# A change to a kernel

A Trainium2 kernel in raw Bass. Each change is traced through the code before it is run; then its result is given, and at the end why.

## The inputs

From the reference program:

~~~python
kernel_name = 'mk_flamingo_gated_d1_seqx_r2_16b317'
~~~

The reference program's inputs, by name, type and shape:

~~~text
x: float32 [16, 256, 1024]
ctx_1024: float32 [16, 256, 512]
mask_Bx1x2048_ff1: float32 [16, 1, 1024]
mask_Bx1x1024_ff1: float32 [16, 1, 512]
g_xattn: float32 [1]
g_ffn: float32 [1]
L0_xattn_wq: float32 [256, 256]
L0_xattn_bq: float32 [256]
L0_xattn_wk: float32 [256, 256]
L0_xattn_bk: float32 [256]
L0_xattn_wv: float32 [256, 256]
L0_xattn_bv: float32 [256]
L0_xattn_wo: float32 [256, 256]
L0_xattn_bo: float32 [256]
L0_xattn_gamma: float32 [256]
L0_xattn_beta: float32 [256]
L0_ffn_w1: float32 [1024, 1024]
L0_ffn_w3: float32 [1024, 1024]
L0_ffn_w2: float32 [1024, 1024]
L0_ffn_wr: float32 [8, 1024]
~~~

## The kernel

This version passes the check below. Parts that the changes do not touch are left out, as marked.

~~~python
from contextlib import ExitStack
import concourse.bass as bass
from concourse import mybir
ALU = mybir.AluOpType
ACT = mybir.ActivationFunctionType
AX = mybir.AxisListType
F32 = mybir.dt.float32
F16 = mybir.dt.float16
I32 = mybir.dt.int32
U32 = mybir.dt.uint32
RMAX = bass.bass_isa.ReduceOp.max
P = 128
NB = 16
S = 256
T = 1024
TC = 512
HD = 32
NE = 8
CH = S // P
TT = T // P
CT = TC // P
PAIRS = NB // 2
TOK = 2 * S
FT = T // P
KT = TOK // P
GROUPS = FT + 2 * KT
STAGES = 15
EPS = 1e-5
SCORE = 1.0 / float(S // 8 ** 0.5)
XS = 1024.0
MS = 8.0
SMALL = 16 * 15
W1_MAX = 1
W1_TR = range(3, 7)
W3_MAX = (0, 1)
W3_TR = range(2, 6)
ROUTER = 6
H1S = 2.0 ** -21
H2S = 2.0 ** -26
def build(nc, a, out):
    ctx = ExitStack()
    def sb(name, shape, dt=F32):
        return ctx.enter_context(nc.sbuf_tensor(name, shape, dt))
    def sem(name):
        return ctx.enter_context(nc.semaphore(name))
    def need(eng, s, count):
        if isinstance(count, int) and count <= 0:
            return
        eng.wait_ge(s, count)
    with ctx:
# ... lines 51 to 53 left out
        w1f, w3f = (w[:, :, :, :].rearrange("p k a t -> p (k a t)").bitcast(F32) for w in (w1b, w3b))
        w1n, w3n = (w.rearrange("p (k f c) -> p k f c", k=FT, f=FT) for w in (w1f, w3f))
# ... lines 56 to 100 left out
        mv2 = sb("mv2", [P, 2, 2])
        mvc = sb("mvc", [P, 8, 2])
        co = sb("co", [P, 4, 2])
        co2 = sb("co2", [P, 4, 2])
        coc = sb("coc", [P, 5, 8])
        dg = sb("dg", [P, CH, HD])
        dr = sb("dr", [P, 3, CH])
        gcol = sb("gcol", [P, 2, CH])
        tg = sb("tg", [P, 2])
        wmx = sb("wmx", [P, FT])
        sc = sb("sc", [P, 3, 4])
        fs = sb("fs", [P, 4])
        lg = sb("lg", [P, KT, 2 * NE])
        lgs = sb("lgs", [P, KT, NE])
        top = sb("top", [P, KT, 8])
        topi = sb("topi", [P, KT, 8], U32)
        topf = sb("topf", [P, KT, 2])
        spare = sb("spare", [P, 1])
        gd = sb("gd", [P, 4, KT])
# ... lines 120 to 124 left out
        wrs = x_hi[0:NE, 0].rearrange("p c t -> p (c t)").bitcast(F32)
        out8 = x_lo[0:NE, 0].rearrange("p c t -> p (c t)").bitcast(F32)
        bank = [ctx.enter_context(nc.psum_tensor(f"bank{n}", [P, 512], F32)) for n in range(8)]
        att = bank[0:4]
        fbk = bank[4:6]
        rbk, abk = bank[6], bank[7]
        wbk = bank[4:8]
        x_in = [sem(f"x_in{b}") for b in range(2)]
        out_done = [sem(f"out_done{b}") for b in range(2)]
        names = """y_in mrow_in w1_in w3_in small_in
            ident_set s_zero sc_zero w_part w_max w_all w_clamp w_bits w_scale w_tr w_hi w_lo wr_tr wr_hi wr_lo
            ws_stat ws_mv ws_var ws_rstd ws_coef ws_norm ws_tr ws_copy
            mask_tr mask_copy mask_sq tg_set gcol_set bias_set fs_part fs_set
            mcur_set ln1_stat ln1_mv ln1_var ln1_rstd ln1_coef xs_ready xhi_ready xlo_ready mtmp_step xpre_ready
            qk_mm qk_evac q_ready sc_mm sm_copy sm_max sm_sub sm_exp sm_sum sm_rec s_ready
            t1_mm t1_evac mt_mm mt_hi mt_lo cb_mm cb_evac
            ub_part ub_ready e_mm e_xt u_ready u_stat cn_mv cn_var cn_rstd cn_mask cn_coef v_ready
            f_mm x2_ready ln2_stat ln2_mv ln2_var ln2_rstd ln2_coef xs2_ready g_mm xt_hi_set xt_lo_set
            z_mm th_ready z_used h_hi h_lo acc_mm acc_ready
# ... lines 144 to 146 left out
        sm = {n: sem(n) for n in names}
# ... lines 148 to 159 left out
        def _(sp):
            def load_x(j):
                for b in range(2):
                    need(sp, out_done[b], 16 * j)
                    need(sp, sm["xs2_ready"], 2 * j + b - 1)
                    sp.dma_start(xa[b], xd[2 * j + b]).then_inc(x_in[b], 16)
            def load_y(q):
                need(sp, sm["qk_mm"], CT * q)
                sp.dma_start(ya[:, :, :], yd[q]).then_inc(sm["y_in"], 16)
            def load_mask(q):
                need(sp, sm["xpre_ready"], q)
                sp.dma_start(mrow[:, :], a["mask"][q, 0, :].partition_broadcast(P)).then_inc(sm["mrow_in"], 16)
            def store(j):
                for b in range(2):
                    q = 2 * j + b
                    need(sp, sm["x2_ready"], 4 * q + 4)
                    sp.dma_start(od[q], xa[b]).then_inc(out_done[b], 16)
            def pair(j, last=False):
                load_x(j)
                for q in (2 * j + 1,) if last else (2 * j + 1, 2 * j + 2):
                    load_y(q)
                    load_mask(q)
                store(j)
            load_x(0)
            for q in (0, 1, 2):
                load_y(q)
                load_mask(q)
            store(0)
            with sp.Fori(0, PAIRS - 2) as i:
                pair(i + 1)
            pair(PAIRS - 1, last=True)
            for b in range(2):
                sp.wait_ge(out_done[b], 16 * PAIRS)
            sp.wait_ge(sm["g_mm"], 4 * NB)
            sp.dma_start(w2st, a["w2"].rearrange("(f p) d -> p f d", p=P)).then_inc(sm["w2_in"], 16)
            sp.dma_start(wrs, out[0, 0:NE, :]).then_inc(sm["row_in"], 16)
            sp.wait_ge(sm["fin_ready"], 2)
            sp.dma_start(out[0, 0:NE, :], out8).then_inc(sm["fin_out"], 16)
            sp.wait_ge(sm["fin_out"], 16)
        @block.gpsimd
        def _(pool):
            pool.memset(ident[:, :], 0.0)
            pool.memset(nhalf[:, :], -0.5)
            pool.memset(minus[:, :], -1.0)
            pool.memset(sc[:, :, :], 0.0).then_inc(sm["sc_zero"], 1)
            pool.memset(sblk[:, :, :, :], 0.0)
            pool.memset(acc[:, :, :], 0.0).then_inc(sm["acc_ready"], 1)
            pool.memset(bv_b[:, :, :], 1.0)
            pool.iota(iot[:, :], pattern=[[1, NE]], base=0, channel_multiplier=0,
                      allow_small_or_imprecise_dtypes=True).then_inc(sm["s_zero"], 1)
            pool.wait_ge(sm["s_zero"], 1)
            pool.affine_select(out=ident[:, :], in_=ident[:, :], compare_op=ALU.not_equal, fill=1.0,
                               base=0, pattern=[[-1, P]], channel_multiplier=1).then_inc(sm["ident_set"], 1)
            def coefs(q, mvt, cot, n, eps, scale, what, used, mask=None):
# ... lines 214 to 229 left out
                pool.tensor_tensor(cot[:, 3, 0:n], cot[:, 1, 0:n], cot[:, 2, 0:n], ALU.mult).then_inc(s_coef, 1)
            def largest(n, k):
                pool.wait_ge(sm["w_max"], n + 1)
                pool.partition_all_reduce(sc[:, k, 1:2], sc[:, k, 0:1], P, RMAX).then_inc(sm["w_all"], 1)
            def ln1(q):
                coefs(q, mv, co, CH, EPS, XS, "ln1", (sm["xs_ready"], q))
            def attention(j, s):
                b, q = s % 2, 2 * j + s % 2
                if s in (0, 1):
                    ln1(q)
                if s in (2, 3):
                    pool.wait_ge(sm["xhi_ready"], q + 1)
                    pool.tensor_tensor(x_lo[:, b], xs[b], x_hi[:, b], ALU.subtract).then_inc(sm["xlo_ready"], 1)
                if s in (4, 5):
                    for n in range(4):
                        c, h = n // 2, slice(TC * (n % 2), TC * (n % 2) + TC)
                        if n == 0:
                            pool.wait_ge(sm["mrow_in"], 16 * (q + 1))
                            pool.wait_ge(sm["gcol_set"], 1)
                            need(pool, sm["xpre_ready"], q)
                        else:
                            pool.wait_ge(sm["mtmp_step"], 7 * q + 2 * n)
                        pool.tensor_tensor(mtmp[:, :], mrow[:, h], gcol[:, 1, c:c + 1].broadcast_to([P, TC]), ALU.mult)\
                            .then_inc(sm["mtmp_step"], 1)
                        pool.wait_ge(sm["mtmp_step"], 7 * q + 2 * n + 1)
                        pool.tensor_tensor(xa[b][:, c, h], xa[b][:, c, h], mtmp[:, :], ALU.add)\
                            .then_inc(sm["mtmp_step" if n < 3 else "xpre_ready"], 1)
                if s in (7, 8):
                    b, q = s - 7, 2 * j + s - 7
                    coefs(q, mvc, coc, TT, EPS * XS * XS, 1.0, "cn", (sm["v_ready"], TT * q), m1c[:, b, :])
                if s in (10, 11):
                    q = 2 * j + s - 10
                    coefs(q, mv2, co2, CH, EPS, XS, "ln2", (sm["xs2_ready"], q))
            ln1(0)
            ln1(1)
            coefs(0, mvc, coc, 8, EPS, 1.0, "ws", None)
            largest(0, 2)
            for s in range(2, STAGES):
                if s == 4:
                    largest(1, 0)
                attention(0, s)
            for s in range(STAGES):
                attention(1, s)
                if s == 0:
                    largest(2, 1)
            with pool.Fori(0, PAIRS - 2) as i:
                for s in range(STAGES):
                    attention(i + 2, s)
        @block.tensor
        def _(pe):
            def prepare():
                pe.wait_ge(sm["ident_set"], 1)
                pe.wait_ge(sm["small_in"], SMALL)
                pe.transpose(fbk[0][:, 0:P], msk, ident[:, :])
                pe.transpose(fbk[0][:, P:P + NB * CT], mskc, ident[0:NB * CT, 0:NB * CT])
                pe.transpose(fbk[0][:, 2 * P:2 * P + 6], vrow, ident[0:6, 0:6]).then_inc(sm["mask_tr"], 1)
                for d in range(FT):
                    last = pe.transpose(fbk[1][:, NE * d:NE * d + NE], wrs[:, P * d:P * d + P], ident[0:NE, 0:NE])
                last.then_inc(sm["wr_tr"], 1)
                pe.wait_ge(sm["ws_norm"], 8)
                for n in range(3):
                    for r in range(4):
                        w, o, c = (r // 2, r % 2, n) if n < 2 else (3, r % 2, r // 2)
                        last = pe.transpose(att[n][:, P * r:P * r + P], ws[:, 2 * w + o, P * c:P * c + P], ident[:, :])
                    last.then_inc(sm["ws_tr"], 1)
                pe.wait_ge(sm["ws_copy"], 3)
            def weight(i):
                src, n = (w1n, w3n)[i // 16], i % 16
                if i == 0:
                    pe.wait_ge(sm["mask_copy"], 1)
                    pe.wait_ge(sm["wr_lo"], 1)
                if n == 0:
                    pe.wait_ge(sm[("w1_in", "w3_in")[i // 16]], 16 * FT)
                need(pe, sm["w_lo"], i - 3 if i < 16 else i - 1)
                bk = wbk[i % 4] if i < 16 else wbk[2 + i % 2]
                for r in range(4):
                    last = pe.transpose(bk[:, P * r:P * r + P], src[:, n // 2, 4 * (n % 2) + r, :], ident[:, :])
                last.then_inc(sm["w_tr"], 1)
            def project(q, b, t):
                if t == 0:
                    pe.wait_ge(sm["y_in"], 16 * (q + 1))
                if b == 0:
                    need(pe, sm["xt_lo_set"], 4 * q - 3 + t)
                elif t == 2:
                    pe.wait_ge(sm["sm_copy"], q)
                for c in range(CH):
                    mm = pe.matmul(att[t][:, :], ya[:, c, P * t:P * t + P], wqk[:, c, :],
                                   start=c == 0, stop=c == CH - 1)
                mm.then_inc(sm["qk_mm"], 1)
            def scores(q, b):
                pe.wait_ge(sm["q_ready"], CT * (q + 1))
                for g in range(CH):
                    for t in range(CT):
                        mm = pe.matmul(att[2][:, P * g:P * g + P], qk[b][:, t, P * g:P * g + P],
                                       qk[b][:, t, S + P * g:S + P * g + P], start=t == 0, stop=t == CT - 1)
                mm.then_inc(sm["sc_mm"], 1)
            def out_times_scores(q, b):
                pe.wait_ge(sm["s_ready"], q + 1)
                if b == 1:
                    pe.wait_ge(sm["cb_evac"], q)
                for g in range(CH):
                    mm = pe.matmul(att[3][:, S * g:S * g + S], sblk[:, b, g, :], wo_t[:, g, :], start=True, stop=True)
                mm.then_inc(sm["t1_mm"], 1)
            def times_value(q, b):
                pe.wait_ge(sm["t1_evac"], q + 1)
                need(pe, *((sm["sm_copy"], q + 2) if b == 0 else (sm["mt_lo"], q)))
                for c in range(CH):
                    for g in range(CH):
                        mm = pe.matmul(att[2][:, S * c:S * c + S], wv_n[:, g, P * c:P * c + P], t1[:, g, :],
                                       start=g == 0, stop=g == CH - 1)
                mm.then_inc(sm["mt_mm"], 1)
                for g in range(CH):
                    mm = pe.matmul(att[3][:, 0:S], bv_b[:, g, :], t1[:, g, :], start=g == 0, stop=g == CH - 1)
                mm.then_inc(sm["cb_mm"], 1)
            def long_product(q, b, t):
                if t == 0:
                    pe.wait_ge(sm["xlo_ready"], q + 1)
                    pe.wait_ge(sm["mt_lo"], q + 1)
                if t >= 4 or b == 1:
                    need(pe, sm["u_ready"], TT * q + t - 3)
                elif t == 3:
                    pe.wait_ge(sm["cb_evac"], q + 2)
                bk = att[t % 4]
                for c in range(CH):
                    pe.transpose(bk[:, P * c:P * c + P], xs[b][:, c, P * t:P * t + P], ident[:, :])
                n = 0
                for c in range(CH):
                    for left, right in ((x_hi, m_hi), (x_hi, m_lo), (x_lo, m_hi)):
                        mm = pe.matmul(bk[:, S:2 * S], left[:, b, c, P * t:P * t + P], right[:, b, c, :],
                                       start=n == 0, stop=n == 5)
                        n += 1
                mm.then_inc(sm["e_mm"], 1)
            def attention_back(q, b, n):
                pe.wait_ge(sm["v_ready"], TT * q + 4 * (n % 2) + 4)
                if b == 1:
                    need(pe, sm["x2_ready"], 4 * q + n - 3)
                else:
                    need(pe, sm["u_ready"], TT * (q + 1) + 5 + n)
                for r in range(4):
                    mm = pe.transpose(att[n][:, P * r:P * r + P],
                                      u[b][:, 4 * (n % 2) + r, P * (n // 2):P * (n // 2) + P], ident[:, :])
                mm.then_inc(sm["f_mm"], 1)
            def tokens_transposed(q, b, n):
# ... lines 373 to 381 left out
                mm.then_inc(sm["g_mm"], 1)
            def attention(j, s, d):
                b = s % 2
                if s in (0, 2) and d % 2 == 0:
                    project(2 * j + s // 2, s // 2, d // 2)
                elif s in (1, 3) and d == 0:
                    scores(2 * j + s // 2, s // 2)
                elif s in (3, 4) and d == 4:
                    out_times_scores(2 * j + s - 3, s - 3)
                elif (s, d) in ((4, 0), (5, 2)):
                    times_value(2 * j + s - 4, s - 4)
                elif s in (7, 8):
                    b = s - 7
                    long_product(2 * j + b, b, d)
                elif s in (10, 11) and d % 2 == 0:
                    attention_back(2 * j + b, b, d // 2)
                elif s in (13, 14) and d % 2 == 0:
                    b = s - 13
                    tokens_transposed(2 * j + b, b, d // 2)
            def ffn(j, g, d):
                if g == GROUPS:
                    j, g = j + 1, 0
                bk = fbk[g % 2]
                if d == 0 and g == 0:
                    need(pe, sm["z_used"], GROUPS * j - 1)
                if d == 0 and g > 1:
                    need(pe, sm["z_used"], GROUPS * j + g - 1)
                if g < FT:
                    if g == 0 and d == 0:
                        pe.wait_ge(sm["xt_lo_set"], 8 * (j + 1))
                    f = slice(P * g, P * g + P)
                    parts = ((w1_hi[:, d, f], xt_hi[:, d, :]), (w1_hi[:, d, f], xt_lo[:, d, :]),
                             (w1_lo[:, d, f], xt_hi[:, d, :]))
                else:
                    if g == FT:
                        pe.wait_ge(sm["h_lo"], GROUPS * j + d + 1)
                    k, f = (g - FT) // 2, slice(TOK * (g % 2), TOK * (g % 2) + TOK)
                    tok = slice(P * k, P * k + P)
                    parts = ((h1_hi[:, d, tok], w3_hi[:, d, f]), (h1_hi[:, d, tok], w3_lo[:, d, f]),
                             (h1_lo[:, d, tok], w3_hi[:, d, f]))
                for n, (left, right) in enumerate(parts):
                    mm = pe.matmul(bk[:, :], left, right, start=d == 0 and n == 0, stop=d == FT - 1 and n == 2)
                if d == FT - 1:
                    mm.then_inc(sm["z_mm"], 1)
            def router(j):
                for k in range(KT):
                    for d in range(FT):
                        for n, x in enumerate((xt_hi, xt_lo)):
                            mm = pe.matmul(rbk[:, 16 * k:16 * k + 16], x[:, d, P * k:P * k + P], wr_t[:, d, :],
                                           start=d == 0 and n == 0, stop=d == FT - 1 and n == 1)
                mm.then_inc(sm["rt_mm"], 1)
# ... lines 433 to 445 left out
            def value_out(n):
                k, h = n // 2, n % 2
                if n == 0:
                    pe.wait_ge(sm["w2_in"], 16)
                need(pe, sm["w2_copy"], n - 3)
                for r in range(4):
                    mm = pe.transpose(att[n % 4][:, P * r:P * r + P], w2st[:, 4 * h + r, P * k:P * k + P], ident[:, :])
                mm.then_inc(sm["w2_tr"], 1)
            def group(j, g, ja=None, w3=False):
                for d in range(FT):
                    if w3 and g in W3_TR and d % 4 == 0:
                        for i in (0, 1):
                            weight(16 + 4 * (g - W3_TR[0]) + d // 2 + i)
                    if ja is not None:
                        attention(ja, g - 1, d)
                    ffn(j, g, d)
                if g == ROUTER:
                    if w3:
                        pe.wait_ge(sm["w_lo"], 32)
                    router(j)
                if FT < g <= GROUPS:
                    gated_sum(j, g - 1)
            def result(ks):
                for h in range(2):
                    for k in ks:
                        mm = pe.matmul(att[h][0:NE, :], acs[:, k, :], w2t[:, k, 512 * h:512 * h + 512],
                                       start=k == 0, stop=k == FT - 1)
                    if k == FT - 1:
                        mm.then_inc(sm["fin_mm"], 1)
            prepare()
            for s in range(STAGES):
                for d in range(FT):
                    attention(0, s, d)
                if s in W1_TR:
                    for i in range(4):
                        weight(4 * (s - W1_TR[0]) + i)
            pe.wait_ge(sm["w_lo"], 16)
            group(0, 0)
            for g in range(1, GROUPS + 1):
                group(0, g, 1, w3=True)
            with pe.Fori(0, PAIRS - 2) as i:
                for g in range(1, GROUPS + 1):
                    group(i + 1, g, i + 2)
            for g in range(1, GROUPS):
                group(PAIRS - 1, g)
                if g >= FT:
                    value_out(2 * (g - FT))
# ... lines 493 to 500 left out
        def _(act):
            def normed(q, b, c_, s_coef, s_done):
                act.wait_ge(s_coef, q + 1)
                for c in range(CH):
                    ins = act.activation(xs[b][:, c, :], xa[b][:, c, :], ACT.Identity,
                                         bias=c_[:, 3, c:c + 1], scale=c_[:, 2, c:c + 1])
                ins.then_inc(s_done, 1)
# ... lines 508 to 512 left out
                       (bo_b[:, :], a["bo"].partition_broadcast(P)),
                       (vrow[0:2, :], a["bv"].rearrange("(c p) -> c p", p=P)),
                       (vrow[2:4, :], a["gamma"].rearrange("(c p) -> c p", p=P)),
                       (vrow[4:6, :], a["beta"].rearrange("(c p) -> c p", p=P)),
                       (graw[:, 0:1], a["g_xattn"].partition_broadcast(P)),
                       (graw[:, 1:2], a["g_ffn"].partition_broadcast(P))]
            assert SMALL == 16 * len(smalls)
            for dst, src in smalls:
                act.dma_start(dst, src).then_inc(sm["small_in"], 16)
            for w, dst in (("w1", w1n), ("w3", w3n)):
                for k in range(FT):
                    act.dma_start(dst[:, k], a[w].rearrange("(f p) (k c) -> k p f c", p=P, c=P)[k])\
                        .then_inc(sm[w + "_in"], 16)
            for b in range(2):
                normed(b, b, co, sm["ln1_coef"], sm["xs_ready"])
            act.wait_ge(sm["small_in"], SMALL)
            act.activation(tg[:, :], graw, ACT.Tanh).then_inc(sm["tg_set"], 1)
            act.wait_ge(sm["ws_coef"], 1)
            for n in range(8):
                dst = wv_n[:, n - 4, :] if n in (4, 5) else ws[:, n, :]
                act.activation(dst, wn[:, n, :], ACT.Identity, bias=coc[:, 3, n:n + 1], scale=coc[:, 2, n:n + 1])\
                    .then_inc(sm["ws_norm"], 1)
            for n in range(3):
                act.wait_ge(sm["ws_tr"], n + 1)
                dst = wqk[:, n, :] if n < 2 else wo_t[:, :, :]
                src = att[n][:, :] if n < 2 else att[n][:, :].rearrange("p (c n) -> p c n", c=CH)
                act.activation(dst, src, ACT.Copy).then_inc(sm["ws_copy"], 1)
            act.wait_ge(sm["w_scale"], 1)
            act.wait_ge(sm["wr_tr"], 1)
            act.activation(wr_t[:, :, 0:NE], fbk[1][:, 0:FT * NE].rearrange("p (d n) -> p d n", d=FT), ACT.Copy,
                           scale=sc[:, 2, 2:3]).then_inc(sm["wr_hi"], 1)
            def weight(i):
                dst, n, k = (w1_hi, w3_hi)[i // 16], i % 16, i // 16
                if n == 0:
                    act.wait_ge(sm["w_scale"], 2 + k)
                act.wait_ge(sm["w_tr"], 2 * (i // 2) + 2)
                bk = wbk[i % 4] if i < 16 else wbk[2 + i % 2]
                act.activation(dst[:, n // 2, 512 * (n % 2):512 * (n % 2) + 512], bk[:, :], ACT.Copy,
                               scale=sc[:, k, 2:3]).then_inc(sm["w_hi"], 1)
            def attention(j, s):
                b, q = s % 2, 2 * j + s % 2
                if s in (0, 1) and not (isinstance(j, int) and j == 0):
                    normed(q, b, co, sm["ln1_coef"], sm["xs_ready"])
                if s in (0, 2):
                    b, q = s // 2, 2 * j + s // 2
                    for t in range(CT):
                        act.wait_ge(sm["qk_evac"], CT * q + t + 1)
                        act.activation(qk[b][:, t, 0:S], qk[b][:, t, 0:S], ACT.Copy, scale=mcc[:, b, t:t + 1])\
                            .then_inc(sm["q_ready"], 1)
                if s in (1, 3):
                    q = 2 * j + s // 2
                    act.wait_ge(sm["sm_sub"], q + 1)
                    act.activation(dg[:, :, :], dg[:, :, :], ACT.Exp, scale=SCORE).then_inc(sm["sm_exp"], 1)
                if s in (4, 5):
                    b, q = s - 4, 2 * j + s - 4
                    act.wait_ge(sm["mt_mm"], q + 1)
                    act.activation(m_hi[:, b], att[2][:, :].rearrange("p (c n) -> p c n", c=CH), ACT.Copy, scale=MS)\
                        .then_inc(sm["mt_hi"], 1)
                    act.wait_ge(sm["cb_mm"], q + 1)
                    act.activation(cb[:, b, :], att[3][:, 0:S], ACT.Copy, scale=XS).then_inc(sm["cb_evac"], 1)
                if s in (3, 4):
                    q = 2 * j + s - 3
                    act.wait_ge(sm["t1_mm"], q + 1)
                    act.activation(t1[:, :, :], att[3][:, :].rearrange("p (c n) -> p c n", c=CH), ACT.Copy)\
                        .then_inc(sm["t1_evac"], 1)
                if s in (4, 5):
                    for t in range(TT):
                        ins = act.activation(u[b][:, t, :], bo_b[:, :], ACT.Copy, scale=m1c[:, b, t:t + 1])
                    ins.then_inc(sm["ub_part"], 1)
                if s in (8, 9):
                    b, q = s - 8, 2 * j + s - 8
                    act.wait_ge(sm["cn_coef"], q + 1)
                    for t in range(TT):
                        act.activation(u[b][:, t, :], u[b][:, t, :], ACT.Identity, bias=coc[:, 3, t:t + 1],
                                       scale=coc[:, 2, t:t + 1]).then_inc(sm["v_ready"], 1)
                if s in (11, 12):
                    normed(2 * j + s - 11, s - 11, co2, sm["ln2_coef"], sm["xs2_ready"])
                if s in (13, 14):
                    b, q = s - 13, 2 * j + s - 13
                    for n in range(4):
                        act.wait_ge(sm["g_mm"], 4 * q + n + 1)
                        act.activation(xt_hi[:, 2 * n:2 * n + 2, S * b:S * b + S],
                                       att[n][:, :].rearrange("p (t n) -> p t n", t=2), ACT.Copy)\
                            .then_inc(sm["xt_hi_set"], 1)
            def ffn(j, g):
                first = g % GROUPS < FT
                act.wait_ge(sm["z_mm"], GROUPS * j + g + 1)
                act.activation(act_t[:, g % 2, :], fbk[g % 2][:, :], ACT.Tanh,
                               scale=fs[:, 0:1] if first else fs[:, 1:2]).then_inc(sm["th_ready"], 1)
                if FT + 2 <= g < GROUPS:
                    act.wait_ge(sm["acc_mm"], 8 * j + g - FT - 1)
                act.wait_ge(sm["z_used"], GROUPS * j + g + 1)
                act.activation(h1_hi[:, g % GROUPS, :] if first else h2_hi[:, g % 2, :], act_t[:, g % 2, :], ACT.Copy,
                               scale=H1S if first else H2S).then_inc(sm["h_hi"], 1)
            def gates(j):
                act.wait_ge(sm["rt_gap"], j + 1)
                act.activation(gd[:, 1, :], gd[:, 0, :], ACT.Exp, scale=fs[:, 2:3]).then_inc(sm["rt_exp"], 1)
            def group(j, g, ja=None, w3=False):
                split = w3 and g in W3_TR
                if split:
                    for i in (0, 1):
                        weight(16 + 4 * (g - W3_TR[0]) + i)
                if ja is not None:
                    attention(ja, g - 1)
                if split:
                    for i in (2, 3):
                        weight(16 + 4 * (g - W3_TR[0]) + i)
                if w3 and g == FT:
                    act.wait_ge(sm["fs_set"], 2)
                ffn(j, g)
                if g == ROUTER + 1:
                    gates(j)
            for s in range(STAGES):
                attention(0, s)
                if s in W1_TR:
                    for i in range(4):
                        weight(4 * (s - W1_TR[0]) + i)
            act.wait_ge(sm["fs_set"], 1)
            group(0, 0)
            for g in range(1, GROUPS + 1):
                group(0, g, 1, w3=True)
            with act.Fori(0, PAIRS - 2) as i:
                for g in range(1, GROUPS + 1):
                    group(i + 1, g, i + 2)
            for g in range(1, GROUPS):
                group(PAIRS - 1, g)
                if g >= FT:
                    for n in (2 * (g - FT), 2 * (g - FT) + 1):
                        act.wait_ge(sm["w2_tr"], n + 1)
                        at = slice(512 * (n % 2), 512 * (n % 2) + 512)
                        act.activation(w2t[:, n // 2, at], att[n % 4][:, :], ACT.Copy).then_inc(sm["w2_copy"], 1)
        @block.vector
        def _(dve):
            def carry():
                dve.memset(spare[:, :], 0.0)
            def scale_of(n, k, src, parts, axes=AX.X):
                dve.tensor_reduce(sc[0:parts, k, 0:1], src, axes, ALU.max,
                                  apply_absolute_value=True).then_inc(sm["w_max"], 1)
                dve.wait_ge(sm["w_all"], n + 1)
                dve.tensor_scalar(sc[:, k, 0:1], sc[:, k, 1:2], 1e-30, None, ALU.max).then_inc(sm["w_clamp"], 1)
                dve.wait_ge(sm["w_clamp"], n + 1)
                si = sc[:, k, :].bitcast(I32)
                dve.tensor_scalar(si[:, 0:1], si[:, 0:1], 0x7F800000, None, ALU.bitwise_and)\
                    .then_inc(sm["w_bits"], 1)
                dve.wait_ge(sm["w_bits"], n + 1)
                dve.tensor_scalar(si[:, 2:3], si[:, 0:1], -1.0, float(268 << 23), ALU.mult, ALU.add)
                dve.tensor_scalar(si[:, 3:4], si[:, 0:1], -float(14 << 23), None, ALU.add)\
                    .then_inc(sm["w_scale"], 1)
                dve.wait_ge(sm["w_scale"], n + 1)
            def prepare():
                dve.wait_ge(sm["small_in"], SMALL)
                for n in range(8):
                    ins = dve.bn_stats(bst2[:, n, :], wn[:, n, :])
                ins.then_inc(sm["ws_stat"], 1)
                dve.wait_ge(sm["ws_stat"], 1)
                for n in range(8):
                    ins = dve.bn_aggr(mvc[:, n, :], bst2[:, n, :])
                ins.then_inc(sm["ws_mv"], 1)
                dve.wait_ge(sm["mask_tr"], 1)
                dve.tensor_copy(vcol, fbk[0][:, 2 * P:2 * P + 6])
                dve.tensor_copy(mtab[:, :, 0:16], fbk[0][:, 0:P].rearrange("p (j n) -> p j n", j=PAIRS))
                dve.tensor_copy(mtab[:, :, 48:56], fbk[0][:, P:P + 64].rearrange("p (j n) -> p j n", j=PAIRS))\
                    .then_inc(sm["mask_copy"], 1)
                dve.wait_ge(sm["mask_copy"], 1)
                dve.tensor_tensor(mtab[:, :, 16:32], mtab[:, :, 0:16], mtab[:, :, 0:16], ALU.mult)
                dve.tensor_tensor(mtab[:, :, 48:56], mtab[:, :, 48:56], mtab[:, :, 48:56], ALU.mult)\
                    .then_inc(sm["mask_sq"], 1)
                dve.wait_ge(sm["mask_sq"], 1)
                dve.tensor_scalar(mtab[:, :, 32:48], mtab[:, :, 16:32], 1.0 / MS, None, ALU.mult)\
                    .then_inc(sm["mask_sq"], 1)
                dve.wait_ge(sm["mask_sq"], 2)
                dve.wait_ge(sm["tg_set"], 1)
                dve.tensor_scalar(gcol[:, :, :], vcol[:, 2:6].rearrange("p (a c) -> p a c", a=2), tg[:, 0:1], None, ALU.mult).then_inc(sm["gcol_set"], 1)
                dve.tensor_scalar(bo_b[:, :], bo_b[:, :], XS, None, ALU.mult)
                dve.wait_ge(sm["s_zero"], 1)
                for g in range(CH):
                    ins = dve.tensor_scalar(bv_b[:, g, :], bv_b[:, g, :], vcol[:, g:g + 1], None, ALU.mult)
                ins.then_inc(sm["bias_set"], 1)
                dve.wait_ge(sm["bias_set"], 1)
                dve.wait_ge(sm["sc_zero"], 1)
                scale_of(0, 2, wrs, NE)
                dve.wait_ge(sm["wr_hi"], 1)
                dve.scalar_tensor_tensor(out=wr_t[:, :, NE:2 * NE],
                                         in0=fbk[1][:, 0:FT * NE].rearrange("p (d n) -> p d n", d=FT), scalar=sc[:, 2, 2:3], in1=wr_t[:, :, 0:NE], op0=ALU.mult, op1=ALU.subtract)\
                    .then_inc(sm["wr_lo"], 1)
            def w3_part(i):
                half = slice(4 * i, 4 * i + 4)
                if i == 0:
                    dve.wait_ge(sm["w3_in"], 16 * FT)
                dve.tensor_reduce(wmx[:, half], w3n[:, half], AX.XY, ALU.max, apply_absolute_value=True)\
                    .then_inc(sm["w_part"], 1)
                if i == 1:
                    dve.wait_ge(sm["w_part"], 2)
                    scale_of(2, 1, wmx[:, :], P)
            def weight(i):
                (hi, lo), n, k = ((w1_hi, w1_lo), (w3_hi, w3_lo))[i // 16], i % 16, i // 16
                at = slice(512 * (n % 2), 512 * (n % 2) + 512)
                bk = wbk[i % 4] if i < 16 else wbk[2 + i % 2]
                dve.wait_ge(sm["w_hi"], i + 1)
                dve.scalar_tensor_tensor(out=lo[:, n // 2, at], in0=bk[:, :], scalar=sc[:, k, 2:3],
                                         in1=hi[:, n // 2, at], op0=ALU.mult, op1=ALU.subtract)\
                    .then_inc(sm["w_lo"], 1)
            def scales(k):
                if k == 0:
                    dve.tensor_scalar(fs[:, 0:1], sc[:, 0, 3:4], 2.0 ** -11, None, ALU.mult)
                    dve.tensor_scalar(fs[:, 2:3], sc[:, 2, 3:4], 1.0 / XS, None, ALU.mult).then_inc(sm["fs_set"], 1)
                else:
                    dve.tensor_scalar(fs[:, 1:2], sc[:, 0, 3:4], sc[:, 1, 3:4], 2.0 ** 9, ALU.mult, ALU.mult)\
                        .then_inc(sm["fs_part"], 1)
                    dve.wait_ge(sm["fs_part"], 1)
                    dve.tensor_scalar(fs[:, 3:4], fs[:, 1:2], tg[:, 1:2], 2.0 ** 26, ALU.mult, ALU.mult)\
                        .then_inc(sm["fs_set"], 1)
# ... lines 725 to 737 left out
            def x_high(q, b):
                dve.wait_ge(sm["xs_ready"], q + 1)
                dve.tensor_copy(x_hi[:, b], xs[b]).then_inc(sm["xhi_ready"], 1)
            def softmax(q, b):
# ... lines 742 to 746 left out
                dve.wait_ge(sm["sm_copy"], q + 1)
                dve.tensor_reduce(dr[:, 0, :], dg[:, :, :], AX.X, ALU.max).then_inc(sm["sm_max"], 1)
                dve.wait_ge(sm["sm_max"], q + 1)
                dve.tensor_tensor(dg[:, :, :], dg[:, :, :], dr[:, 0, :].unsqueeze(2).broadcast_to([P, CH, HD]),
                                  ALU.subtract).then_inc(sm["sm_sub"], 1)
                dve.wait_ge(sm["sm_exp"], q + 1)
                dve.tensor_reduce(dr[:, 1, :], dg[:, :, :], AX.X, ALU.add).then_inc(sm["sm_sum"], 1)
                dve.wait_ge(sm["sm_sum"], q + 1)
                dve.reciprocal(dr[:, 2, :], dr[:, 1, :]).then_inc(sm["sm_rec"], 1)
# ... lines 756 to 761 left out
            def bias_tiles(q, b):
                dve.wait_ge(sm["ub_part"], q + 1)
                dve.wait_ge(sm["cb_evac"], q + 1)
                for t in range(TT):
                    ins = dve.scalar_tensor_tensor(out=u[b][:, t, :], in0=cb[:, b, :], scalar=m2c[:, b, t:t + 1],
                                                   in1=u[b][:, t, :], op0=ALU.mult, op1=ALU.add)
                ins.then_inc(sm["ub_ready"], 1)
            def attention_out(q, b):
                dve.wait_ge(sm["ub_ready"], q + 1)
                def stats(t):
                    dve.wait_ge(sm["u_ready"], TT * q + t + 1)
                    dve.bn_stats(bst2[:, t, :], u[b][:, t, :]).then_inc(sm["u_stat"], 1)
# ... lines 774 to 789 left out
            def residual(q, b):
                dve.wait_ge(sm["xpre_ready"], q + 1)
                dve.wait_ge(*((sm["ln1_mv"], q + 2) if b == 0 else (sm["ln2_mv"], q)))
                def stats(n):
                    dve.wait_ge(sm["x2_ready"], 4 * q + n + 1)
                    dve.bn_stats(bst[:, n, :], xa[b][:, n // 2, TC * (n % 2):TC * (n % 2) + TC])\
                        .then_inc(sm["ln2_stat"], 1)
# ... lines 797 to 809 left out
                ins.then_inc(sm["ln2_mv"], 1)
            def attention(j, s):
                if s == 0:
                    need(dve, sm["cn_coef"], 2 * j)
                    need(dve, sm["q_ready"], 2 * CT * j)
                    dve.tensor_copy(mcur[:, :], mtab[:, j, :]).then_inc(sm["mcur_set"], 1)
                    dve.wait_ge(sm["mcur_set"], j + 1)
                first = isinstance(j, int) and j == 0
                if s in (0, 1) and not first:
                    ln1(j, s)
                if s in (0, 2):
                    b, q = s // 2, 2 * j + s // 2
                    for t in range(CT):
                        dve.wait_ge(sm["qk_mm"], CT * q + t + 1)
                        dve.tensor_tensor(qk[b][:, t, :], att[t][:, :], qkb_b[:, :], ALU.add)\
                            .then_inc(sm["qk_evac"], 1)
                if s in (1, 3):
                    softmax(2 * j + s // 2, s // 2)
                if s in (1, 2) and not first:
                    x_high(2 * j + s - 1, s - 1)
                if s in (5, 6):
                    bias_tiles(2 * j + s - 5, s - 5)
                if s in (4, 5):
                    b, q = s - 4, 2 * j + s - 4
                    dve.wait_ge(sm["mt_hi"], q + 1)
                    dve.scalar_tensor_tensor(out=m_lo[:, b], in0=att[2][:, :].rearrange("p (c n) -> p c n", c=CH), scalar=MS,
                                             in1=m_hi[:, b], op0=ALU.mult, op1=ALU.subtract).then_inc(sm["mt_lo"], 1)
                if s in (7, 8):
                    attention_out(2 * j + s - 7, s - 7)
                if s in (10, 11):
                    residual(2 * j + s - 10, s - 10)
                if s in (13, 14):
                    b, q = s - 13, 2 * j + s - 13
                    for n in range(4):
                        dve.wait_ge(sm["xt_hi_set"], 4 * q + n + 1)
                        dve.tensor_tensor(xt_lo[:, 2 * n:2 * n + 2, S * b:S * b + S],
                                          att[n][:, :].rearrange("p (t n) -> p t n", t=2),
                                          xt_hi[:, 2 * n:2 * n + 2, S * b:S * b + S], ALU.subtract)\
                            .then_inc(sm["xt_lo_set"], 1)
            def ffn(j, g):
                buf, first = act_t[:, g % 2, :], g % GROUPS < FT
                dve.wait_ge(sm["th_ready"], GROUPS * j + g + 1)
                dve.scalar_tensor_tensor(out=buf, in0=buf, scalar=1.0, in1=fbk[g % 2][:, :], op0=ALU.add, op1=ALU.mult)\
                    .then_inc(sm["z_used"], 1)
                dve.wait_ge(sm["h_hi"], GROUPS * j + g + 1)
                hi = h1_hi[:, g % GROUPS, :] if first else h2_hi[:, g % 2, :]
                lo = h1_lo[:, g % GROUPS, :] if first else h2_lo[:, g % 2, :]
                dve.scalar_tensor_tensor(out=lo, in0=buf, scalar=H1S if first else H2S, in1=hi,
                                         op0=ALU.mult, op1=ALU.subtract).then_inc(sm["h_lo"], 1)
            def top_two(j):
                dve.wait_ge(sm["rt_mm"], j + 1)
                dve.tensor_copy(lg[:, :, :], rbk[:, 0:KT * 16].rearrange("p (k n) -> p k n", k=KT))\
                    .then_inc(sm["rt_copy"], 1)
                dve.wait_ge(sm["rt_copy"], j + 1)
                dve.tensor_tensor(lgs[:, :, :], lg[:, :, 0:NE], lg[:, :, NE:2 * NE], ALU.add).then_inc(sm["rt_sum"], 1)
                dve.wait_ge(sm["rt_sum"], j + 1)
                carry()
                for k in range(KT):
                    ins = dve.max(top[:, k, :], lgs[:, k, :])
                ins.then_inc(sm["rt_max"], 1)
                dve.wait_ge(sm["rt_max"], j + 1)
                dve.tensor_tensor(gd[:, 0, :], top[:, :, 1], top[:, :, 0], ALU.subtract).then_inc(sm["rt_gap"], 1)
                for k in range(KT):
                    ins = dve.max_index(topi[:, k, :], top[:, k, :], lgs[:, k, :])
                ins.then_inc(sm["rt_idx"], 1)
                dve.wait_ge(sm["rt_idx"], j + 1)
                dve.tensor_copy(topf[:, :, :], topi[:, :, 0:2]).then_inc(sm["rt_idx2"], 1)
            def gates(j):
                dve.wait_ge(sm["rt_exp"], j + 1)
                dve.tensor_scalar(gd[:, 0, :], gd[:, 1, :], 1.0, None, ALU.add).then_inc(sm["rt_den"], 1)
                dve.wait_ge(sm["rt_den"], j + 1)
                dve.reciprocal(gd[:, 2, :], gd[:, 0, :]).then_inc(sm["rt_g1"], 1)
                dve.wait_ge(sm["rt_idx2"], j + 1)
                for n, e in enumerate((e1t, e2t)):
                    ins = dve.tensor_tensor(e[:, :, :], iot[:, :].unsqueeze(1).broadcast_to([P, KT, NE]),
                                            topf[:, :, n].unsqueeze(2).broadcast_to([P, KT, NE]), ALU.is_equal)
                ins.then_inc(sm["rt_eq"], 1)
                dve.wait_ge(sm["rt_g1"], j + 1)
                dve.tensor_tensor(gd[:, 3, :], gd[:, 1, :], gd[:, 2, :], ALU.mult).then_inc(sm["rt_g2"], 1)
                dve.wait_ge(sm["rt_eq"], j + 1)
                dve.wait_ge(sm["rt_g2"], j + 1)
                for n, e in enumerate((e1t, e2t)):
                    ins = dve.tensor_tensor(e[:, :, :], e[:, :, :], gd[:, 2 + n, :].unsqueeze(2).broadcast_to([P, KT, NE]),
                                            ALU.mult)
                ins.then_inc(sm["rt_sel"], 1)
                dve.wait_ge(sm["rt_sel"], j + 1)
                dve.tensor_tensor(e1t[:, :, :], e1t[:, :, :], e2t[:, :, :], ALU.add).then_inc(sm["rt_gate"], 1)
                dve.wait_ge(sm["rt_gate"], j + 1)
                dve.tensor_copy(gts[:, :, 0:NE], e1t[:, :, :]).then_inc(sm["gates_hi"], 1)
                dve.wait_ge(sm["gates_hi"], j + 1)
                dve.tensor_tensor(gts[:, :, NE:2 * NE], e1t[:, :, :], gts[:, :, 0:NE], ALU.subtract)\
                    .then_inc(sm["gates_ready"], 1)
            def group(j, g, ja=None, w3=False):
                split = w3 and g in W3_TR
                if g == ROUTER + 2:
                    gates(j)
                if split:
                    for i in (0, 1):
                        weight(16 + 4 * (g - W3_TR[0]) + i)
                if ja is not None:
                    attention(ja, g - 1)
                if split:
                    for i in (2, 3):
                        weight(16 + 4 * (g - W3_TR[0]) + i)
                ffn(j, g)
                if w3 and g in W3_MAX:
                    w3_part(W3_MAX.index(g))
                    if g == W3_MAX[1]:
                        scales(1)
                if g == ROUTER + 1:
                    top_two(j)
            def add_sums(j):
                dve.wait_ge(sm["acc_mm"], 8 * (j + 1))
                dve.wait_ge(sm["acc_ready"], j + 1)
                dve.tensor_tensor(acc[:, :, :], acc[:, :, :], abk[:, 0:P].rearrange("p (k n) -> p k n", k=FT),
                                  ALU.add).then_inc(sm["acc_ready"], 1)
            def last_sums(h):
                blocks = slice(4 * h, 4 * h + 4)
                dve.wait_ge(sm["acc_mm"], 8 * PAIRS - 1 + h)
                dve.wait_ge(sm["acc_ready"], PAIRS + h)
                dve.tensor_tensor(acc[:, blocks, :], acc[:, blocks, :],
                                  abk[:, 64 * h:64 * h + 64].rearrange("p (k n) -> p k n", k=4), ALU.add)\
                    .then_inc(sm["acc_ready"], 1)
                dve.wait_ge(sm["acc_ready"], PAIRS + 1 + h)
                dve.tensor_tensor(acs[:, blocks, :], acc[:, blocks, 0:NE], acc[:, blocks, NE:2 * NE], ALU.add)\
                    .then_inc(sm["acs_set"], 1)
            ln1(0, 0)
            ln1(0, 1)
            prepare()
            x_high(0, 0)
            x_high(1, 1)
            for s in range(STAGES):
                attention(0, s)
                if s == W1_MAX:
                    dve.wait_ge(sm["w1_in"], 16 * FT)
                    scale_of(1, 0, w1f, P)
                    scales(0)
                if s in W1_TR:
                    for i in range(4):
                        weight(4 * (s - W1_TR[0]) + i)
            group(0, 0, w3=True)
            for g in range(1, GROUPS + 1):
                group(0, g, 1, w3=True)
            add_sums(0)
            with dve.Fori(0, PAIRS - 2) as i:
                for g in range(1, GROUPS + 1):
                    group(i + 1, g, i + 2)
                add_sums(i + 1)
            for g in range(1, GROUPS - 1):
                group(PAIRS - 1, g)
            last_sums(0)
            ffn(PAIRS - 1, GROUPS - 1)
            last_sums(1)
            dve.wait_ge(sm["row_in"], 16)
# ... lines 964 to 969 left out
_INS = {"x": "x", "ctx": "ctx_1024", "mask": "mask_Bx1x2048_ff1", "mask_cond": "mask_Bx1x1024_ff1",
# ... lines 971 to 975 left out
def kernel(**inputs):
# ... lines 977 to 982 left out
    for short, name in _INS.items():
        v = _np.ascontiguousarray(inputs[name])
        arrays[f"in_{short}_dram"] = v
        aps[short] = nc.dram_tensor(f"in_{short}_dram", v.shape, _mybir.dt.from_np(v.dtype), kind="ExternalInput").ap()
    out = nc.dram_tensor("out_0_dram", (NB, S, T), _mybir.dt.from_np(_np.dtype("float32")), kind="ExternalOutput").ap()
# ... lines 988 to 991 left out
~~~

## The check

Each version is built for the chip and then run in the instruction-level simulator with its race detector on. The run must end, and the outputs must be finite and agree with the reference within bounds. A version can fail by a data race, a semaphore race, a deadlock, NaN or inf, wrong values, a read of memory that it has not written, or a refusal by the build. The simulator fills memory that was never written with NaN and refuses most reads of bytes that still belong to an earlier tile. The race detector takes semaphore waits and drains, with what follows from them, as order. Queue order serves between TensorE's matmuls and transposes, except in the row-tile case below; on another engine it does not order a compute instruction's write after an earlier compute instruction's read, whatever the distance. It also counts as data races, when nothing orders them, two engines on one PSUM bank and 32-partition quadrant, reads included; two matmuls from different row tiles of one tiling mode into one bank and quadrant; and two Pool instructions in which different Q7 cores both read or both write the same 16 partitions, the cores being counted from each operand's start partition. A wait on an engine's compute instruction covers its earlier compute instructions. Most reads of SBUF or PSUM bytes last written under another tensor's name are refused, padding included.

## Change 1, to the kernel above

~~~diff
--- before.py
+++ after.py
@@ -30,11 +30,9 @@
 XS = 1024.0
 MS = 8.0
 SMALL = 16 * 15
-W1_MAX = 1
 W1_TR = range(3, 7)
-W3_MAX = (0, 1)
-W3_TR = range(2, 6)
-ROUTER = 6
+W3_TR = range(4, 8)
+ROUTER = 7
 H1S = 2.0 ** -21
 H2S = 2.0 ** -26
 def build(nc, a, out):
@@ -107,7 +105,7 @@
         dr = sb("dr", [P, 3, CH])
         gcol = sb("gcol", [P, 2, CH])
         tg = sb("tg", [P, 2])
-        wmx = sb("wmx", [P, FT])
+        wmx = sb("wmx", [P, 2, FT])
         sc = sb("sc", [P, 3, 4])
         fs = sb("fs", [P, 4])
         lg = sb("lg", [P, KT, 2 * NE])
@@ -131,7 +129,7 @@
         wbk = bank[4:8]
         x_in = [sem(f"x_in{b}") for b in range(2)]
         out_done = [sem(f"out_done{b}") for b in range(2)]
-        names = """y_in mrow_in w1_in w3_in small_in
+        names = """y_in mrow_in w1a_in w1b_in w3a_in w3b_in small_in
             ident_set s_zero sc_zero w_part w_max w_all w_clamp w_bits w_scale w_tr w_hi w_lo wr_tr wr_hi wr_lo
             ws_stat ws_mv ws_var ws_rstd ws_coef ws_norm ws_tr ws_copy
             mask_tr mask_copy mask_sq tg_set gcol_set bias_set fs_part fs_set
@@ -181,7 +179,13 @@
                     load_mask(q)
                 store(j)
             load_x(0)
-            for q in (0, 1, 2):
+            load_y(0)
+            load_mask(0)
+            for w, dst in (("w1", w1n), ("w3", w3n)):
+                for k in range(FT):
+                    sp.dma_start(dst[:, k], a[w].rearrange("(f p) (k c) -> k p f c", p=P, c=P)[k])\
+                        .then_inc(sm[w + "ab"[k // 4] + "_in"], 16)
+            for q in (1, 2):
                 load_y(q)
                 load_mask(q)
             store(0)
@@ -268,13 +272,10 @@
                 if s == 4:
                     largest(1, 0)
                 attention(0, s)
-            for s in range(STAGES):
-                attention(1, s)
-                if s == 0:
-                    largest(2, 1)
-            with pool.Fori(0, PAIRS - 2) as i:
+            largest(2, 1)
+            with pool.Fori(0, PAIRS - 1) as i:
                 for s in range(STAGES):
-                    attention(i + 2, s)
+                    attention(i + 1, s)
         @block.tensor
         def _(pe):
             def prepare():
@@ -299,7 +300,8 @@
                     pe.wait_ge(sm["mask_copy"], 1)
                     pe.wait_ge(sm["wr_lo"], 1)
                 if n == 0:
-                    pe.wait_ge(sm[("w1_in", "w3_in")[i // 16]], 16 * FT)
+                    for half in "ab":
+                        pe.wait_ge(sm[f"w{1 + 2 * (i // 16)}{half}_in"], 64)
                 need(pe, sm["w_lo"], i - 3 if i < 16 else i - 1)
                 bk = wbk[i % 4] if i < 16 else wbk[2 + i % 2]
                 for r in range(4):
@@ -474,11 +476,11 @@
                         mm.then_inc(sm["fin_mm"], 1)
             prepare()
             for s in range(STAGES):
-                for d in range(FT):
-                    attention(0, s, d)
                 if s in W1_TR:
                     for i in range(4):
                         weight(4 * (s - W1_TR[0]) + i)
+                for d in range(FT):
+                    attention(0, s, d)
             pe.wait_ge(sm["w_lo"], 16)
             group(0, 0)
             for g in range(1, GROUPS + 1):
@@ -519,10 +521,6 @@
             assert SMALL == 16 * len(smalls)
             for dst, src in smalls:
                 act.dma_start(dst, src).then_inc(sm["small_in"], 16)
-            for w, dst in (("w1", w1n), ("w3", w3n)):
-                for k in range(FT):
-                    act.dma_start(dst[:, k], a[w].rearrange("(f p) (k c) -> k p f c", p=P, c=P)[k])\
-                        .then_inc(sm[w + "_in"], 16)
             for b in range(2):
                 normed(b, b, co, sm["ln1_coef"], sm["xs_ready"])
             act.wait_ge(sm["small_in"], SMALL)
@@ -620,13 +618,13 @@
                 if w3 and g == FT:
                     act.wait_ge(sm["fs_set"], 2)
                 ffn(j, g)
-                if g == ROUTER + 1:
+                if g == ROUTER:
                     gates(j)
             for s in range(STAGES):
-                attention(0, s)
                 if s in W1_TR:
                     for i in range(4):
                         weight(4 * (s - W1_TR[0]) + i)
+                attention(0, s)
             act.wait_ge(sm["fs_set"], 1)
             group(0, 0)
             for g in range(1, GROUPS + 1):
@@ -645,8 +643,8 @@
         def _(dve):
             def carry():
                 dve.memset(spare[:, :], 0.0)
-            def scale_of(n, k, src, parts, axes=AX.X):
-                dve.tensor_reduce(sc[0:parts, k, 0:1], src, axes, ALU.max,
+            def scale_of(n, k, src, parts):
+                dve.tensor_reduce(sc[0:parts, k, 0:1], src, AX.X, ALU.max,
                                   apply_absolute_value=True).then_inc(sm["w_max"], 1)
                 dve.wait_ge(sm["w_all"], n + 1)
                 dve.tensor_scalar(sc[:, k, 0:1], sc[:, k, 1:2], 1e-30, None, ALU.max).then_inc(sm["w_clamp"], 1)
@@ -691,19 +689,20 @@
                 dve.wait_ge(sm["bias_set"], 1)
                 dve.wait_ge(sm["sc_zero"], 1)
                 scale_of(0, 2, wrs, NE)
+                largest_part(0, 0)
                 dve.wait_ge(sm["wr_hi"], 1)
                 dve.scalar_tensor_tensor(out=wr_t[:, :, NE:2 * NE],
                                          in0=fbk[1][:, 0:FT * NE].rearrange("p (d n) -> p d n", d=FT), scalar=sc[:, 2, 2:3], in1=wr_t[:, :, 0:NE], op0=ALU.mult, op1=ALU.subtract)\
                     .then_inc(sm["wr_lo"], 1)
-            def w3_part(i):
+            def largest_part(k, i):
                 half = slice(4 * i, 4 * i + 4)
-                if i == 0:
-                    dve.wait_ge(sm["w3_in"], 16 * FT)
-                dve.tensor_reduce(wmx[:, half], w3n[:, half], AX.XY, ALU.max, apply_absolute_value=True)\
+                dve.wait_ge(sm[f"w{1 + 2 * k}{'ab'[i]}_in"], 64)
+                dve.tensor_reduce(wmx[:, k, half], (w1n, w3n)[k][:, half], AX.XY, ALU.max, apply_absolute_value=True)\
                     .then_inc(sm["w_part"], 1)
                 if i == 1:
-                    dve.wait_ge(sm["w_part"], 2)
-                    scale_of(2, 1, wmx[:, :], P)
+                    dve.wait_ge(sm["w_part"], 2 * k + 2)
+                    scale_of(1 + k, k, wmx[:, k, :], P)
+                    scales(k)
             def weight(i):
                 (hi, lo), n, k = ((w1_hi, w1_lo), (w3_hi, w3_lo))[i // 16], i % 16, i // 16
                 at = slice(512 * (n % 2), 512 * (n % 2) + 512)
@@ -901,7 +900,7 @@
                     .then_inc(sm["gates_ready"], 1)
             def group(j, g, ja=None, w3=False):
                 split = w3 and g in W3_TR
-                if g == ROUTER + 2:
+                if g == ROUTER + 1:
                     gates(j)
                 if split:
                     for i in (0, 1):
@@ -912,11 +911,7 @@
                     for i in (2, 3):
                         weight(16 + 4 * (g - W3_TR[0]) + i)
                 ffn(j, g)
-                if w3 and g in W3_MAX:
-                    w3_part(W3_MAX.index(g))
-                    if g == W3_MAX[1]:
-                        scales(1)
-                if g == ROUTER + 1:
+                if g == ROUTER:
                     top_two(j)
             def add_sums(j):
                 dve.wait_ge(sm["acc_mm"], 8 * (j + 1))
@@ -939,15 +934,15 @@
             x_high(0, 0)
             x_high(1, 1)
             for s in range(STAGES):
-                attention(0, s)
-                if s == W1_MAX:
-                    dve.wait_ge(sm["w1_in"], 16 * FT)
-                    scale_of(1, 0, w1f, P)
-                    scales(0)
                 if s in W1_TR:
                     for i in range(4):
                         weight(4 * (s - W1_TR[0]) + i)
-            group(0, 0, w3=True)
+                attention(0, s)
+                if s == 0:
+                    largest_part(0, 1)
+                if s in (12, 14):
+                    largest_part(1, (s - 12) // 2)
+            group(0, 0)
             for g in range(1, GROUPS + 1):
                 group(0, g, 1, w3=True)
             add_sums(0)
~~~

### Trace

1. Hunks in order.
 - Constants: `W1_MAX` and `W3_MAX` go, `W3_TR` becomes 4..7 and `ROUTER` becomes 7 (banks 6 and 7).
 - `wmx` grows to [P, 2, FT], 32 more bytes per partition.
 - `w1_in`/`w3_in` become `w1a_in w1b_in w3a_in w3b_in`.
 - SP now issues the 16 weight DMAs after x, y(0), mask(0); ACT's copies of them go.
 - Pool: `largest(2, 1)` moves before pair 1, whose stages join the Fori.
 - PE: `weight(0)`/`weight(16)` wait on two halves; w1 transposes precede `attention(0, s)`.
 - ACT: w1 evacuation precedes attention; `gates` is keyed to `ROUTER`.
 - DVE: `largest_part(k, i)` replaces `w3_part` and the w1 maximum; weights precede attention; `top_two` is at g=7 and `gates` at g=8.

2. Weight DMAs. Does SP block before issuing them? `load_x(0)` has counts 0, -1 and 0; `load_y(0)` and `load_mask(0)` have 0; `need` drops all of these. The 16 DMAs carry no wait. The old ACT copies carried none either, so no ordering wait is removed. k=0..3 increments the "a" semaphore and k=4..7 "b": 4 × 16 = 64 each. Every wait asks for 64, the full count, so no partial completion can satisfy it. Per engine the descriptors are about 8 partitions × 8 runs of 512 bytes, far below 65,535. `load_y(1)` still waits `qk_mm` 4, which project(0) supplies without any weight.

3. Readers of raw weights. PE waits both halves before weight 0 and weight 16. `largest_part` waits its own half, and `half = slice(4 * i, 4 * i + 4)` matches `k // 4`. No printed reader of the old names is left. The definitions of `w1b`, `w1_hi` and the like are left out; `w1f` bitcasts an F16 buffer, so hi and lo may lie over the raw bytes and overwriting must be checked.

4. In-place overwrite. ACT's `weight(i)` waits `w_scale` at 2 + k, then `w_tr` at `2 * (i // 2) + 2`, so both transposes of the block are complete. For k=0, `w_scale` 2 follows both w1 maxima on DVE, which waits `w_part` 2. For k=1, `w_scale` 3 follows stage 14's reduction. DVE writes lo only after `w_hi`. Raw reads therefore precede overwrites even if the buffers coincide.

5. `wmx` and counts. `w_part` goes 1, 2 for w1 and 3, 4 for w3; the waits are 2 and 4, that is `2 * k + 2`. Rows are separate for k, so the later writes do not overlap the earlier read. `scale_of(1 + k, k, ...)` gives n=1 and n=2; `w_max` reaches 2 and 3, and pool's `largest(1, 0)` and `largest(2, 1)` wait for exactly those. Operands are an XY reduction of [P,4,8,128] to [P,4], then X of [P,8] to [P,1]; all SBUF F32 on VectorE. The nested functions are defined before `prepare()` is called.

6. Does the maximum chain deadlock? DVE's `prepare` runs `scale_of(0,...)`, whose Pool reply follows ln1(0), ln1(1) and the ws coefficients; those inputs came earlier. Next it waits `w1a_in`, then `wr_hi`. After attention(0,0) it does part b and waits `w_all` 2. Pool reaches `largest(1, 0)` at s=4, after stages 2 and 3, which need `xhi_ready` 1 and 2; DVE did both `x_high` calls before the stages. At stage 14 DVE waits `w_all` 3; Pool needs its stages through 14, whose last input is `ln2_mv` 2 from DVE stage 11. The bodies of `coefs` and `residual` are partly left out, but the moved call sits after those stages on both queues. This closes.

7. w1 transposes before attention. At s=3 PE issues weights 0..3 with `w_lo` needs at most 0; banks 4 and 5 are released by `mask_copy` and `wr_lo`. ACT has `w_scale` 2 from DVE stage 0. DVE follows `w_hi`. At s=4, weights 4..7 need `w_lo` 1..4, supplied by DVE's stage 3 weights, issued before its attention(0,3). At s=6, weight 15 needs 12. All three engines use weights-then-attention order. PE's `project(1)` at s=2 needs `sm_copy` 1 from DVE stage 1, ahead of any weight. PE then waits `w_lo` 16 before banks 4 and 5 serve `ffn`.

8. w3 at g=4..7, beside stages 3..6. At g=4, weight 16 needs `w_lo` 15 and 17 needs 16. At d=4, weight 18 needs 17 and weight 19 needs 18: DVE's first two, done before its attention(1,3). ACT's first two wait `w_tr` 18, issued at d=0. Weight 20 at g=5 needs 19, from DVE after attention(1,3), whose PE work is already issued. PE's `times_value` at stage 5 needs `t1_evac` and `mt_lo`, from stage 4 on ACT and DVE. At g=7, weight 30 needs 29 and 31 needs 30. Stage 6 on DVE is `bias_tiles`, fed by ACT stage 5. No cycle.

9. Router at g=7. Could bank 6 collide with w3 evacuation? PE waits `w_lo` 32 first; ACT's reads precede DVE's through `w_hi`. Bank 7 is first used by the gated sum at g=9, after that wait on the same queue; `gated_sum` itself is partly left out. w3_hi is first multiplied at g=8, also after it.

10. Router handshake. PE: ffn(j,7), then router, then `rt_mm`. DVE: ffn(j,7), then `top_two` waits `rt_mm`. ACT: ffn(j,7), then gates waits `rt_gap`. DVE's gates at g=8 waits `rt_exp`. Old DVE and ACT positions were ROUTER + 1 = 7 and ROUTER + 2 = 8, so only PE moved. `xt_hi` is rewritten at stage 13 (g=14) after a `g_mm` that comes later on PE than router. The next router's overwrite of bank 6 follows `z_used` values that DVE posts after `rt_copy`. The last pair also runs g=7.

11. Pool loop: Fori(0, 7) with i + 1 covers pairs 1..7. Values such as `7 * q + 2 * n` begin at q=2, so every register count is positive. `fs_set`: scales(0) at stage 0 and scales(1) at stage 14 give 1 and 2; ACT waits 1 and, at g=8, 2. `scales` writes different `fs` columns from those ACT reads at the time.

12. Two more semaphores and 32 bytes are small; the totals cannot be formed from the printed lines. The riskiest new access is the router's write of bank 6 in the same group as the last w3 tiles, closed by `pe.wait_ge(sm["w_lo"], 32)`. The forecast is that every check is met, with left-out lines the remaining doubt.

Verdict before the run: it passes the check (chance of passing: 88 in 100).

### Result

The version failed with a data race.

~~~text
PsumBankConflict: PSUM bank conflict (core 0): PE WRITE(bank2) and the earlier Activation READ(bank2) both use PSUM bank 2, partitions 0-31, and nothing orders them: the earlier instruction is Activation instruction #67 and engine PE is only synchronized with Activation instructions through #66.
Prior Instruction I-3488 : ACT Activation wait:S[mt_mm]>=2 out=[dt.float16@m_hi_set+512:[[1024, 128], [1, 512]]] in=[dt.float32@bank2_set:[[512, 128], [1, 512]], 0, 8, 0] func=ActivationFunctionType.Copy  update:S[mt_hi]++1
Current Instruction I-626 :  PE Matmult out=[dt.float32@bank2_set:[[512, 128], [1, 128]]] in=[dt.float32@ident_set:[[128, 128], [1, 128]], dt.float32@xbuf_set+4352:[[8192, 128], [1, 128]]] start_tensor_calc=True stop_tensor_calc=True is_transpose=True tile_size=(128, 128) tile_position=(0, 0) 
~~~

## Trying a fix

The message says that PE, in `long_product(0, 0, 2)`, overwrites bank 2 while Activation #67, the `m_hi` copy behind `mt_mm` 2, may still read it; PE is synchronized only through Activation #66. The branches before t=2 wait only `mt_lo` 1, and `cb_evac` 2 comes at t=3. Formerly weight 15 at stage 6 waited `w_lo` 12, which DVE posted after `mt_lo` 2 of attention(0,5). The change puts weights before `attention(0, s)`, so weights 8 to 11 precede that read: `w_lo` 12 now covers Activation only up to weight 11. In later pairs the `z_used` wait of `ffn` still covers it. A repair must order bank 2 after both the Activation and DVE reads. `mt_lo` at q + 2 gives both, since DVE waits `mt_hi`; the new weight order stays.

~~~diff
--- before.py
+++ after.py
@@ -350,4 +350,6 @@
                 if t >= 4 or b == 1:
                     need(pe, sm["u_ready"], TT * q + t - 3)
+                elif t == 2:
+                    pe.wait_ge(sm["mt_lo"], q + 2)
                 elif t == 3:
                     pe.wait_ge(sm["cb_evac"], q + 2)
~~~

For b=0, `mt_lo` q + 2 is posted by DVE at stage 5, from the product that PE issued at stage 5, so the wait at stage 7 adds no cycle. It closes both reads of bank 2; banks 0 and 1 are covered by `q_ready` and bank 3 by `cb_evac`. Other printed hand-overs of banks 0 to 3 in pair 0 carry their own waits or are covered by an earlier wait on PE such as `q_ready`. The remaining risk is a second ordering in left-out lines that also leaned on `w_lo`. Chance of passing: 87 in 100.

The patched version passed the check.

The run confirms that ordering t=2 behind `mt_lo` q + 2 removes the reported conflict and that no other fails the check; the patched version was not run on a chip. It cures the fault and keeps the reordering whole, giving up only the unsafe overlap. One claim is too narrow: before t=2 PE waits not only `mt_lo` 1 but also `pe.wait_ge(sm["xlo_ready"], q + 1)`, which does not order bank 2.

## Why change 1 failed

The deciding rule, in the check and the Trainium skill's PSUM page alike, is that engines sharing a bank and quadrant must be ordered. In the passing kernel the w1 tiles supplied that order by accident, since `long_product` had no wait of its own at t=2 with b = 0. That page says hardware does not arbitrate: overlap raises an error and spoils reads. A late copy would also read overwritten data, so a chip can be harmed, depending on timing (not run).

The trace in hindsight. Step 7 went wrong. It treated the swap as a deadlock question: "All three engines use weights-then-attention order." It checked that the `w_lo` counts would be supplied and that banks 4 and 5 were released, but not what the old `w_lo` waits had ordered besides weights. It noted "weight 15 needs 12" and asked only whether that count is reached.

No step visited `long_product`. Setting its t=2 case against the bank 2 reads at stage 5 shows the missing wait. Later pairs differ: PE at g=8 needs `z_used` 16j + 7 at d=0, and DVE posts that after stage 5, so only pair 0 was exposed.

Step 12's forecast that every check is met was therefore false, and so was its ranking: the riskiest access was not the router's write of bank 6, which has its own wait, but the stage 7 transpose into bank 2, which had lost its order. Steps 2, 5 and 9 hold for the waits and counts they name, and the patched version leaves those untouched.

To carry over. When work is reordered on several engines, recompute what each remaining semaphore count implies about earlier instructions on the posting queue. Then check every reuse of a PSUM bank or an SBUF buffer that had no wait of its own, the first pair separately from later ones.
